# Final layernorm, shared-expert gating and last residual add spread over ScalarE, GpSimd and VectorE

A Trainium2 kernel in raw Bass, reviewed for correctness before it was run.

## The reference

~~~python
import numpy as np
import jax
import jax.numpy as jnp
def _softmax(x, axis=-1):
    return jax.nn.softmax(x, axis=axis)
def _gelu(x):
    return jax.nn.gelu(x, approximate=True)
def _silu(x):
    return jax.nn.silu(x)
def _sigmoid(x):
    return jax.nn.sigmoid(x)
def _layernorm(x, axis=-1, eps=1e-05):
    m = jnp.mean(x, axis=axis, keepdims=True)
    v = jnp.var(x, axis=axis, keepdims=True)
    return (x - m) / jnp.sqrt(v + eps)
def _scatter_add(tgt, idx, src, axis=0):
    return tgt.at[idx].add(src)
def _segment_sum(src, seg, n):
    return jax.ops.segment_sum(src, seg, n)
kernel_name = 'mk_sandwich_d1_jaxref_r4_cadaa4'
def setup_inputs(seed: int=0):
    np.random.seed(seed)
    _w = jnp.asarray
    def _L0_attn_setup():
        import math
        import jax, jax.numpy as jnp
        import numpy as np
        D_MODEL = 512
        NUM_HEADS = 16
        D_HEAD = D_MODEL // NUM_HEADS
        THETA = 10000.0
        def _rope_tables(seq_len, d_head):
            idx = jnp.arange(0, d_head, 2, dtype=jnp.float32)
            inv_freq = THETA ** (-idx / d_head)
            angles = jnp.arange(seq_len, dtype=jnp.float32)[:, None] * inv_freq[None, :]
            return (jnp.cos(angles), jnp.sin(angles))
        def _apply_rope(x, cos, sin):
            B, H, S, d = x.shape
            xp = x.reshape(B, H, S, d // 2, 2)
            xe, xo = (xp[..., 0], xp[..., 1])
            rot = jnp.stack([xe * cos - xo * sin, xe * sin + xo * cos], axis=-1)
            return rot.reshape(B, H, S, d)
        key = jax.random.key(seed)
        k_x, k_q, k_k, k_v, k_o = jax.random.split(key, 5)
        std = math.sqrt(2.0 / (D_MODEL + D_MODEL))
        x = jax.random.normal(k_x, (4, 512, D_MODEL), dtype=jnp.float32)
        Wq = jax.random.normal(k_q, (D_MODEL, D_MODEL), dtype=jnp.float32) * std
        Wk = jax.random.normal(k_k, (D_MODEL, D_MODEL), dtype=jnp.float32) * std
        Wv = jax.random.normal(k_v, (D_MODEL, D_MODEL), dtype=jnp.float32) * std
        Wo = jax.random.normal(k_o, (D_MODEL, D_MODEL), dtype=jnp.float32) * std
        return {'x': x, 'Wq': Wq, 'Wk': Wk, 'Wv': Wv, 'Wo': Wo}
    _L0_attn_in = _L0_attn_setup()
    def _L0_ffn_setup():
        import jax, jax.numpy as jnp
        import numpy as np
        E = 64
        K = 8
        D = 512
        F = 128
        FS = 128
        key = jax.random.key(seed)
        ks = jax.random.split(key, 9)
        s = 0.02
        return {'x': jax.random.normal(ks[0], (2, 256, D), jnp.float32), 'router_w': jax.random.normal(ks[1], (E, D), jnp.float32) * s, 'Wg': jax.random.normal(ks[2], (E, F, D), jnp.float32) * s, 'Wu': jax.random.normal(ks[3], (E, F, D), jnp.float32) * s, 'Wd': jax.random.normal(ks[4], (E, D, F), jnp.float32) * s, 'Wsg': jax.random.normal(ks[5], (FS, D), jnp.float32) * s, 'Wsu': jax.random.normal(ks[6], (FS, D), jnp.float32) * s, 'Wsd': jax.random.normal(ks[7], (D, FS), jnp.float32) * s, 'Wse': jax.random.normal(ks[8], (1, D), jnp.float32) * s}
    _L0_ffn_in = _L0_ffn_setup()
    _d = {'L0_attn_x': _L0_attn_in['x'], 'L0_attn_Wq': _L0_attn_in['Wq'], 'L0_attn_Wk': _L0_attn_in['Wk'], 'L0_attn_Wv': _L0_attn_in['Wv'], 'L0_attn_Wo': _L0_attn_in['Wo'], 'L0_ffn_router_w': _L0_ffn_in['router_w'], 'L0_ffn_Wg': _L0_ffn_in['Wg'], 'L0_ffn_Wu': _L0_ffn_in['Wu'], 'L0_ffn_Wd': _L0_ffn_in['Wd'], 'L0_ffn_Wsg': _L0_ffn_in['Wsg'], 'L0_ffn_Wsu': _L0_ffn_in['Wsu'], 'L0_ffn_Wsd': _L0_ffn_in['Wsd'], 'L0_ffn_Wse': _L0_ffn_in['Wse']}
    _x0 = _d['L0_attn_x']
    _d['L0_attn_x'] = jax.random.normal(jax.random.fold_in(jax.random.key(seed), 1), (4, 512, 512), dtype=_x0.dtype)
    del _x0
    return _d
def reference(L0_attn_x, L0_attn_Wq, L0_attn_Wk, L0_attn_Wv, L0_attn_Wo, L0_ffn_router_w, L0_ffn_Wg, L0_ffn_Wu, L0_ffn_Wd, L0_ffn_Wsg, L0_ffn_Wsu, L0_ffn_Wsd, L0_ffn_Wse):
    def _L0_attn_ref(x, Wq, Wk, Wv, Wo):
        import math
        import jax, jax.numpy as jnp
        import numpy as np
        D_MODEL = 512
        NUM_HEADS = 16
        D_HEAD = D_MODEL // NUM_HEADS
        THETA = 10000.0
        def _rope_tables(seq_len, d_head):
            idx = jnp.arange(0, d_head, 2, dtype=jnp.float32)
            inv_freq = THETA ** (-idx / d_head)
            angles = jnp.arange(seq_len, dtype=jnp.float32)[:, None] * inv_freq[None, :]
            return (jnp.cos(angles), jnp.sin(angles))
        def _apply_rope(x, cos, sin):
            B, H, S, d = x.shape
            xp = x.reshape(B, H, S, d // 2, 2)
            xe, xo = (xp[..., 0], xp[..., 1])
            rot = jnp.stack([xe * cos - xo * sin, xe * sin + xo * cos], axis=-1)
            return rot.reshape(B, H, S, d)
        B, S, D = x.shape
        H, dh = (NUM_HEADS, D_HEAD)
        def proj(W):
            y = jnp.einsum('bsi,oi->bso', x, W)
            return y.reshape(B, S, H, dh).transpose(0, 2, 1, 3)
        q, k, v = (proj(Wq), proj(Wk), proj(Wv))
        cos, sin = _rope_tables(S, dh)
        q = _apply_rope(q, cos, sin)
        k = _apply_rope(k, cos, sin)
        scores = jnp.einsum('bhqd,bhkd->bhqk', q.astype(jnp.float32), k.astype(jnp.float32)) / math.sqrt(dh)
        causal = jnp.tril(jnp.ones((S, S), dtype=bool))
        scores = jnp.where(causal, scores, jnp.finfo(jnp.float32).min)
        probs = jax.nn.softmax(scores, axis=-1).astype(v.dtype)
        attn = jnp.einsum('bhqk,bhkd->bhqd', probs, v)
        attn = attn.transpose(0, 2, 1, 3).reshape(B, S, D)
        return jnp.einsum('bsi,oi->bso', attn, Wo)
    def _L0_ffn_ref(x, router_w, Wg, Wu, Wd, Wsg, Wsu, Wsd, Wse):
        import jax, jax.numpy as jnp
        import numpy as np
        E = 64
        K = 8
        D = 512
        F = 128
        FS = 128
        B, S, _ = x.shape
        T = B * S
        xt = x.reshape(T, D)
        logits = xt @ router_w.T
        probs = jax.nn.softmax(logits.astype(jnp.float32), axis=-1)
        top_w, top_i = jax.lax.top_k(probs, K)
        top_w = top_w / jnp.sum(top_w, axis=-1, keepdims=True)
        comb = jnp.zeros((T, E), jnp.float32)
        comb = comb.at[jnp.arange(T)[:, None], top_i].set(top_w)
        comb = comb.astype(x.dtype)
        def step(acc, ws):
            wg_e, wu_e, wd_e, we = ws
            h = jax.nn.silu(xt @ wg_e.T) * (xt @ wu_e.T) @ wd_e.T
            return (acc + we[:, None] * h, None)
        routed, _ = jax.lax.scan(step, jnp.zeros_like(xt), (Wg, Wu, Wd, comb.T))
        shared = jax.nn.silu(xt @ Wsg.T) * (xt @ Wsu.T) @ Wsd.T
        shared = jax.nn.sigmoid(xt @ Wse.T) * shared
        return (routed + shared).reshape(B, S, D)
    x = L0_attn_x
    x = x + _layernorm(_L0_attn_ref(_layernorm(x, axis=-1), L0_attn_Wq, L0_attn_Wk, L0_attn_Wv, L0_attn_Wo), axis=-1)
    x = x + _layernorm(_L0_ffn_ref(_layernorm(x, axis=-1), L0_ffn_router_w, L0_ffn_Wg, L0_ffn_Wu, L0_ffn_Wd, L0_ffn_Wsg, L0_ffn_Wsu, L0_ffn_Wsd, L0_ffn_Wse), axis=-1)
    return x
_drawn_inputs = setup_inputs
def setup_inputs(seed=0):
    import zlib
    import numpy as np
    out = dict(_drawn_inputs(seed))
    spreads = {}
    factors = {}
    for name, (base, spread) in spreads.items():
        noise = np.random.default_rng([zlib.crc32(name.encode()), seed]).standard_normal(out[name].shape)
        drawn = base * np.exp(spread * noise) if base else spread * noise
        out[name] = jnp.asarray(drawn.astype(out[name].dtype))
    for name, factor in factors.items():
        out[name] = (out[name] * factor).astype(out[name].dtype)
    return out
~~~

## The kernel before

This version passed the check below.

Parts that the change does not touch are left out, as marked.

~~~python
from contextlib import ExitStack
import numpy as np
import concourse.bass as bass
from concourse import mybir
FP32 = mybir.dt.float32
FP16 = mybir.dt.float16
INT32 = mybir.dt.int32
ACT = mybir.ActivationFunctionType
ALU = mybir.AluOpType
AX = mybir.AxisListType
P = 128
B, S, D = 4, 512, 512
H, DH = 16, 32
E, K, F = 64, 8, 128
THETA = 10000.0
EPS = 1e-5
TB = S // P
TILES = B * TB
DC = D // P
HG = P // DH
G = H // HG
QKV = 3 * P
UNITS = H * TB
GU = UNITS // G
GATEUP = 2 * F
MASKED = -1.0e38
SCALE = float(DH) ** -0.5
WCOLS = DC * GATEUP + D
NW = 8
XROW = D + E
HIGH = (B * S * K + E * (P - 1)) // P + 1
RING = 8
STEPS = {"proj": (0, 4, 8, 12), "qkt": (4, 8, 12, 15)}
LAST_STEPS = {"xt": (0, 2, 4, 6), "proj": (2, 5, 8, 11), "qkt": (7, 9, 12, 15)}
FIRST_STEPS = [("xt", 0), ("xt", 1), ("proj", 0), ("xt", 2), ("proj", 1), ("xt", 3), ("proj", 2), ("qkt", 0),
               ("proj", 3), ("qkt", 1), ("qkt", 2), ("qkt", 3)]
NORM_X_AT = (2 * GU + 13, 2 * GU + 15, 3 * GU + 1, 3 * GU + 3)
def misc_steps(g, s, last):
    if g == G - 1 and last:
        return []
    steps = STEPS if g < G - 1 else LAST_STEPS
    return [(kind, t) for t in range(TB) for kind in steps if steps[kind][t] == s]
def sandwich_kernel(nc, x, wqkv, wo, router, experts, rope, mask, headmask, ident, before, ones, upto, below,
                    steps, count, token, out):
    ctx = ExitStack()
    with ctx:
        def sb(name, shape, dtype=FP32):
            return ctx.enter_context(nc.sbuf_tensor(name, shape, dtype))
        def sem(name):
            return ctx.enter_context(nc.semaphore(name))
        x_sb = sb("x_sb", [P, TILES, D])
        attn_t = sb("attn_t", [P, TILES, G, P])
        x2_t = sb("x2_t", [P, DC, B * S])
# ... lines 54 to 68 left out
        stats = sb("stats", [P, TILES, 6])
        moments = sb("moments", [P, TILES, 2])
        rstd = sb("rstd", [P, TILES])
        small = sb("small", [P, 4, 8])
        top = sb("top", [P, TILES, K])
# ... lines 74 to 127 left out
        x2_rows = nc.dram_tensor("x2_rows", (B * S, XROW), FP32).ap()
        sum_rows = [nc.dram_tensor(f"sum_rows{p}", (B * S, D), FP32).ap() for p in range(2)]
        ps = ctx.enter_context(nc.psum_tensor("ps", [P, 8, 512], FP32))
# ... lines 131 to 135 left out
        NIN = 15
# ... lines 137 to 159 left out
        s_attn = sem("s_attn")
        s_own = sem("s_own")
        s_y_ps = sem("s_y_ps")
        s_var = sem("s_var")
        s_sq = sem("s_sq")
        s_stat = sem("s_stat")
        s_x1 = sem("s_x1")
        s_x2 = sem("s_x2")
        s_x2t_ps = sem("s_x2t_ps")
        s_x2t = sem("s_x2t")
        s_log_ps = sem("s_log_ps")
        s_log = sem("s_log")
        s_zero = sem("s_zero")
        s_neg = sem("s_neg")
        s_e1 = sem("s_e1")
        s_route = sem("s_route")
        s_comb = sem("s_comb")
        s_cnt_ps = sem("s_cnt_ps")
        s_cnt = sem("s_cnt")
        s_ends_ps = sem("s_ends_ps")
        s_slots_ps = sem("s_slots_ps")
        s_slots = sem("s_slots")
        s_row_ps = sem("s_row_ps")
        s_tables = sem("s_tables")
        s_high = sem("s_high")
        s_one_used = sem("s_one_used")
        s_table_ps = sem("s_table_ps")
        s_table = sem("s_table")
        s_sgu = sem("s_sgu")
        s_silu = sem("s_silu")
        s_up = sem("s_up")
# ... lines 191 to 193 left out
        s_sdn = sem("s_sdn")
        s_sy = sem("s_sy")
        s_ready = sem("s_ready")
        s_idx = sem("s_idx")
        s_weight = sem("s_weight")
        s_issue = sem("s_issue")
        s_xg_ps = sem("s_xg_ps")
        s_xg = sem("s_xg")
        s_gu = sem("s_gu")
        s_gate = sem("s_gate")
        s_hid = sem("s_hid")
        s_ht_ps = sem("s_ht_ps")
        s_ht = sem("s_ht")
        s_dn = sem("s_dn")
        s_y = sem("s_y")
        s_sum = sem("s_sum")
        s_lnb = sem("s_lnb")
        s_lnf = sem("s_lnf")
        s_lnd = sem("s_lnd")
        s_norm = sem("s_norm")
        s_fin = sem("s_fin")
        s_out = sem("s_out")
        s_x2d = [sem(f"s_x2d{p}") for p in range(2)]
        s_tok = sem("s_tok")
        s_combd = sem("s_combd")
        s_wl = [sem(f"s_wl{r}") for r in range(NW)]
        s_ws = sem("s_ws")
        s_gather = [sem(f"s_gather{p}") for p in range(2)]
        s_scatter = [sem(f"s_scatter{p}") for p in range(2)]
        s_sums = [sem(f"s_sums{p}") for p in range(4)]
        block = ctx.enter_context(nc.Block())
        x_v = x.rearrange("(t p) d -> p t d", p=P)
        out_v = out.rearrange("(t p) d -> p t d", p=P)
        sums_v = [r.rearrange("(t p) d -> p t d", p=P) for r in sum_rows]
        x2_v = x2_rows.rearrange("(t p) d -> p t d", p=P)
        LOADS = [(ident_sb[:, :], ident), (rope_sb[:, :, :], rope), (hmask_sb[:, :], headmask),
                 (mask_sb[:, :], mask), (wo_sb[:, :, :], wo), (router_sb[:, :, :], router),
# ... lines 231 to 243 left out
        def _(sp):
            sp.dma_start(x_sb[:, 0:TB, :], x_v[:, 0:TB, :]).then_inc(s_xin[0], 16)
            sp.dma_start(ident_sb[:, :], ident).then_inc(s_in[I_IDENT], 16)
            sp.dma_start(wqkv_sb[:, :, 0, :], wqkv[:, :, 0, :]).then_inc(s_in[I_WQKV0], 16)
# ... lines 248 to 250 left out
            for b in range(1, B):
                sp.dma_start(x_sb[:, b * TB:(b + 1) * TB, :], x_v[:, b * TB:(b + 1) * TB, :]).then_inc(s_xin[b], 16)
            for i in range(I_WO, len(LOADS)):
                sp.dma_start(*LOADS[i]).then_inc(s_in[i], 16)
# ... lines 255 to 270 left out
            with sp.Fori(0, E // NW - 1) as j:
                for r in range(NW):
                    end = sp.value_load(ends_i[0:1, bass.ts(j * NW + r, 1)], min_val=1, max_val=HIGH)
                    sp.wait_ge(s_dn, end)
                    sp.dma_start(w_ring[:, r, :], experts[j * NW + (r + NW)]).then_inc(s_wl[r], 16)
                    if r >= 2:
                        sp.wait_ge(s_wl[r - 2], (j + 2) * 16)
                        sp.sem_inc(s_ready, 1)
                for r in range(NW - 2, NW):
                    sp.wait_ge(s_wl[r], (j + 2) * 16)
                    sp.sem_inc(s_ready, 1)
            pairs = sp.value_load(pairs_i[0:1, 1:2], min_val=HIGH // 2 - TILES * 2, max_val=HIGH // 2 - 1)
            for p in range(2):
                sp.wait_ge(s_scatter[p], (pairs + (3 - p)) * 16)
            for b in range(B):
                if b >= 2:
                    sp.wait_ge(s_sum, (b - 1) * TB)
                for p in range(2):
                    sp.dma_start(sums[:, b % 2, p, :, :], sums_v[p][:, b * TB:(b + 1) * TB, :]).then_inc(s_sums[b], 16)
            for i in range(TILES):
                sp.wait_ge(s_fin, i + 1)
                sp.dma_start(out_v[:, i, :], x_sb[:, i, :]).then_inc(s_out, 16)
            sp.wait_ge(s_out, 16 * TILES)
        @block.gpsimd
        def _(pool):
            def rope_group_tile(i4, g, t):
                n = (i4 + g) * TB + t
                src = qkv[:, g % 2, t, 0:2 * P]
                pair = src.rearrange("p (h j e) -> p h j e", h=2 * HG, e=2)
                sin_pair = rope_sin[:, :].rearrange("p (h j e) -> p h j e", h=2 * HG, e=2)
                heads = src.rearrange("p (h d) -> p h d", h=2 * HG)
                cos = rope_sb[:, t, 0:DH].rearrange("p (o d) -> p o d", o=1).broadcast_to([P, 2 * HG, DH])
                nsin = rope_sb[:, t, DH:DH + 16].rearrange("p (o d) -> p o d", o=1).broadcast_to([P, 2 * HG, 16])
                psin = rope_sb[:, t, DH + 16:DH + 32].rearrange("p (o d) -> p o d", o=1).broadcast_to([P, 2 * HG, 16])
                pool.wait_ge(s_qkv, n + 1)
                pool.tensor_tensor(out=rope_cos[:, :].rearrange("p (h d) -> p h d", h=2 * HG), in0=heads,
                                   in1=cos, op=ALU.mult).then_inc(s_rtmp, 1)
                pool.tensor_tensor(out=sin_pair[:, :, :, 0], in0=pair[:, :, :, 1], in1=nsin,
                                   op=ALU.mult).then_inc(s_rtmp, 1)
                pool.tensor_tensor(out=sin_pair[:, :, :, 1], in0=pair[:, :, :, 0], in1=psin,
                                   op=ALU.mult).then_inc(s_rtmp, 1)
                pool.wait_ge(s_rtmp, (n + 1) * 3)
                pool.tensor_tensor(out=roped[:, t % 2, :], in0=rope_cos[:, :], in1=rope_sin[:, :],
                                   op=ALU.add).then_inc(s_rope, 1)
                pool.wait_ge(s_rope, n + 1)
            pool.memset(zeros, 0.0).then_inc(s_zero, 1)
# ... lines 317 to 333 left out
            for i in range(TILES):
                pool.wait_ge(s_stat, i + 1)
                pool.tensor_tensor(out=x_sb[:, i, :], in0=x_sb[:, i, :], in1=delta[:, i % 2, :],
                                   op=ALU.add).then_inc(s_x1, 1)
            for i in range(TILES):
                pool.wait_ge(s_up, i + 1)
                if i >= 2:
                    pool.wait_ge(s_sht, i - 1)
                pool.tensor_tensor(out=hidden[:, i % 2, :], in0=gate[:, i % 2, :], in1=up_s[:, i % 2, :],
                                   op=ALU.mult).then_inc(s_shid, 1)
            def gather(p):
                pool.indirect_dma_start(rows[:, p, :], None, x2_rows,
                                        bass.IndirectOffsetOnAxis(ap=idx[:, p, 0:1], axis=0)).then_inc(s_gather[p], 16)
            def scatter(p):
                pool.indirect_dma_start(sum_rows[p], bass.IndirectOffsetOnAxis(ap=idx[:, p, 1:2], axis=0), y_sb[:, p, :],
                                        None, bounds_check=last_row, oob_is_err=False,
                                        compute_op=ALU.add).then_inc(s_scatter[p], 16)
            last_row = pool.to_reg(B * S - 1)
            for p in range(2):
# ... lines 353 to 365 left out
                for p in range(2):
                    t = j * 2 + (p + 2)
                    pool.wait_ge(s_idx, t + 3)
                    pool.wait_ge(s_xg_ps, t + 1)
                    pool.wait_ge(s_weight, t + 1)
                    pool.sem_inc(s_issue, 1)
                    gather(p)
                    pool.wait_ge(s_y, t - 1)
                    pool.sem_inc(s_issue, 1)
                    scatter(p)
            pool.wait_ge(s_y, pairs * 2 + 1)
            pool.sem_inc(s_issue, 1)
            scatter(0)
            for p in range(2):
                pool.wait_ge(s_gather[p], (pairs + 2) * 16)
            for i in range(TILES):
                pool.wait_ge(s_norm, i + 1)
                pool.tensor_tensor(out=x_sb[:, i, :], in0=x_sb[:, i, :], in1=y_shared[:, i, :],
                                   op=ALU.add).then_inc(s_fin, 1)
        @block.scalar
        def _(act):
            def root(first, last, k):
                act.wait_ge(s_ln, k)
                act.activation(rstd[:, first * TB:last * TB], moments[:, first * TB:last * TB, 1],
                               ACT.Sqrt).then_inc(s_std, 1)
            root(0, 1, 1)
            def evac_xt(b4, t):
                act.wait_ge(s_xt_ps, b4 + t + 1)
                act.activation(x_t[:, :, bass.ts(t, P)], turn_bank.rearrange("p (c n) -> p c n", c=DC),
                               ACT.Copy).then_inc(s_xt, 1)
            def evac_qkv(i4, g, t):
                n = (i4 + g) * TB + t
                act.wait_ge(s_qkv_ps, n + 1)
                act.activation(qkv[:, g % 2, t, :], qkv_bank[:, 0:QKV], ACT.Copy).then_inc(s_qkv, 1)
            for kind, t in FIRST_STEPS:
                if kind == "xt":
# ... lines 402 to 405 left out
            def exp(b, u):
                act.wait_ge(s_masked, b * UNITS + (u + 1))
                n = (u % GU // HG + 1) * P
                act.activation(probs[:, u % 4, 0:n], s_bank[u % 3][:, 0:n], ACT.Exp, bias=neg_max[:, u % 4:u % 4 + 1],
                               scale=-1.0, accum_out=den[:, u % 4:u % 4 + 1]).then_inc(s_exp, 1)
            def evac_pt(b, u):
                qt = u % GU // HG
                act.wait_ge(s_turned, b * UNITS + (u + 1))
                act.activation(probs_t[:, u % 8, 0:qt + 1, :],
                               pt_bank[u % 2].rearrange("p (k n) -> p k n", k=TB)[:, 0:qt + 1, :],
                               ACT.Copy).then_inc(s_pt, 1)
            def evac_attn(b, n):
                g, qt = divmod(n, TB)
                act.wait_ge(s_av, b * (G * TB) + (n + 1))
                act.activation(attn_t[:, b * TB + qt, g, :], av_bank[:, 0:P], ACT.Copy).then_inc(s_attn, 1)
            def batch(b, last):
                for u in range(3):
# ... lines 423 to 437 left out
            for i in range(TILES + 5):
# ... lines 439 to 448 left out
                if 4 <= i < TILES + 4:
                    k = i - 4
                    act.wait_ge(s_x2t_ps, k + 1)
                    act.activation(x2_t[:, :, bass.ts(k, P)], ps[:, 2 + k % 2, :].rearrange("p (c n) -> p c n", c=DC),
                                   ACT.Copy).then_inc(s_x2t, 1)
                if i >= 5:
                    k = i - 5
                    act.wait_ge(s_log_ps, k + 1)
                    act.activation(logits[:, k, :], ps[:, 4 + k % 2, 0:E + 1], ACT.Copy).then_inc(s_log, 1)
            act.wait_ge(s_neg, 1)
            for i in range(TILES):
                act.activation(prob_e[:, i, :], logits[:, i, 0:E], ACT.Exp, bias=rt[:, 0, i:i + 1],
                               accum_out=rt[:, 1, i:i + 1]).then_inc(s_e1, 1)
            act.activation(rt[:, 4, :], logits[:, :, E], ACT.Exp, scale=-1.0).then_inc(s_e1, 1)
            for i in range(TILES + 1):
                if i < TILES:
                    act.wait_ge(s_sgu, i + 1)
                    if i >= 2:
                        act.wait_ge(s_shid, i - 1)
                    act.activation(gate[:, i % 2, :], ps[:, 2 + i % 2, 0:F], ACT.Silu).then_inc(s_silu, 1)
                    act.activation(up_s[:, i % 2, :], ps[:, 2 + i % 2, F:GATEUP], ACT.Copy).then_inc(s_up, 1)
                if i >= 1:
                    k = i - 1
                    act.wait_ge(s_sht, k + 1)
                    act.activation(hidden_t[:, k % 2, :], ps[:, 4, 0:P], ACT.Copy).then_inc(s_shte, 1)
                    act.wait_ge(s_sdn, k + 1)
                    act.activation(y_shared[:, k, :], ps[:, 5, :], ACT.Copy).then_inc(s_sy, 1)
            act.wait_ge(s_tables, 4)
            pairs = act.value_load(pairs_i[0:1, 1:2], min_val=HIGH // 2 - TILES * 2, max_val=HIGH // 2 - 1)
            def turned(t, p):
                need = act.value_load(weights_i[0:1, bass.ts(t, 1)], min_val=1, max_val=E)
                act.wait_ge(s_ready, need)
                act.wait_ge(s_xg_ps, t + 1)
                act.activation(rows_t[:, p, :, :], ps[:, p, :].rearrange("p (c n) -> p c n", c=DC),
                               ACT.Copy).then_inc(s_xg, 1)
            def silu(t, p):
                act.wait_ge(s_gu, t + 1)
                act.activation(gate[:, p, :], ps[:, 2 + p, 0:F], ACT.Silu).then_inc(s_gate, 1)
            turned(0, 0)
            silu(0, 0)
            turned(1, 1)
            with act.Fori(0, pairs) as j:
                for p in range(2):
                    t = j * 2 + (p + 1)
                    silu(t, (p + 1) % 2)
                    turned(t + 1, p)
            act.preload_act_table(ACT.Sqrt)
            for b in range(B):
                act.wait_ge(s_lnb, b + 1)
                act.activation(rstd[:, bass.ts(b, TB)], moments[:, bass.ts(b, TB), 1], ACT.Sqrt).then_inc(s_lnf, 1)
        @block.tensor
        def _(pe):
            def xt(b4, t):
                pe.wait_ge(s_xn, b4 + t + 1)
                if t == 0 and not isinstance(b4, int):
                    pe.wait_ge(s_qkt, b4 * G)
                elif t > 0:
                    pe.wait_ge(s_xt, b4 + t)
                for c in range(DC):
                    mm = pe.transpose(turn_bank[:, bass.ts(c, P)], xn[:, t % 2, bass.ts(c, P)], ident_sb[:, :])
                mm.then_inc(s_xt_ps, 1)
            def proj(i4, g, t, after_xt=None):
                if after_xt is not None:
                    pe.wait_ge(s_xt, after_xt + t + 1)
                n = (i4 + g) * TB + t
                if not (isinstance(n, int) and n == 0):
                    pe.wait_ge(s_qkv, n)
                for c in range(DC):
                    mm = pe.matmul(qkv_bank[:, 0:QKV], x_t[:, c, bass.ts(t, P)], wqkv_sb[:, c, g % G, :],
                                   start=(c == 0), stop=(c == DC - 1))
                mm.then_inc(s_qkv_ps, 1)
            def qkt(i4, g, t, after_xt=None):
                n = (i4 + g) * TB + t
                pe.wait_ge(s_rope, n + 1)
                if after_xt is not None:
                    pe.wait_ge(s_xt, after_xt)
                elif not (isinstance(n, int) and n == 0):
                    pe.wait_ge(s_qkt, n)
                for c in range(2):
                    mm = pe.transpose(turn_bank[:, bass.ts(c, P)], roped[:, t % 2, bass.ts(c, P)], ident_sb[:, :])
                mm.then_inc(s_qkt_ps, 1)
            pe.wait_ge(s_in[I_IDENT], 16)
# ... lines 531 to 632 left out
            def shared_down(i):
                pe.wait_ge(s_shte, i + 1)
                if i >= 1:
                    pe.wait_ge(s_sy, i)
                pe.matmul(ps[:, 5, :], hidden_t[:, i % 2, :], w_ring[:, NW - 1, DC * GATEUP:WCOLS],
                          start=True, stop=True).then_inc(s_sdn, 1)
# ... lines 639 to 727 left out
        def _(dve):
            def moments_of_input(first, last):
                done, n, k = 2 * first * TB, (last - first) * TB, 2 * min(first, 1)
                for b in range(first, last):
                    dve.wait_ge(s_xin[b], 16)
                    for t in range(b * TB, (b + 1) * TB):
                        dve.bn_stats(stats[:, t, :], x_sb[:, t, :]).then_inc(s_moments, 1)
                dve.wait_ge(s_moments, done + n)
                for t in range(first * TB, last * TB):
                    dve.bn_aggr(moments[:, t, :], stats[:, t, :]).then_inc(s_moments, 1)
                dve.wait_ge(s_moments, done + 2 * n)
                variances = moments[:, first * TB:last * TB, 1]
                dve.tensor_scalar(variances, variances, EPS, None, ALU.add).then_inc(s_ln, 1)
                dve.wait_ge(s_std, k // 2 + 1)
                roots = rstd[:, first * TB:last * TB]
                dve.reciprocal(roots, roots).then_inc(s_ln, 1)
                dve.wait_ge(s_ln, k + 2)
            moments_of_input(0, 1)
            def norm_x(b4, t, first=False):
# ... lines 747 to 749 left out
                dve.tensor_scalar(xn[:, t % 2, :], _row(x_sb, m),
                                  _col2(moments, m, 0), _col(rstd, m), ALU.subtract, ALU.mult).then_inc(s_xn, 1)
            def _row(t, m):
                return t[:, m, :]
# ... lines 754 to 757 left out
            def take_qkt(i4, g, t):
# ... lines 759 to 762 left out
                hm = hmask_sb[:, :].rearrange("p (h o) -> p h o", o=1).broadcast_to([P, HG, P])
                dve.tensor_tensor(out=q_pad[:, g % 2, :, bass.ts(t, P)], in0=q, in1=hm, op=ALU.mult).then_inc(s_qkt, 1)
            dve.wait_ge(s_in[I_HMASK], 16)
            for t in range(TB):
# ... lines 767 to 778 left out
            def normed(b, u):
                k, n = u % 4, (u % GU // HG + 1) * P
                dve.wait_ge(s_exp, b * UNITS + (u + 1))
                dve.reciprocal(rden[:, k:k + 1], den[:, k:k + 1]).then_inc(s_recip, 1)
                dve.wait_ge(s_recip, b * UNITS + (u + 1))
                dve.tensor_scalar(probs[:, k, 0:n], probs[:, k, 0:n], rden[:, k:k + 1], None, ALU.mult).then_inc(s_probs, 1)
            def batch(b, last):
                for u in range(3):
# ... lines 787 to 802 left out
            own = [1]
            def step(ins):
                own[0] += 1
                ins.then_inc(s_own, 1)
# ... lines 807 to 811 left out
            for i in range(TILES + 3):
# ... lines 813 to 824 left out
                if 0 <= b < TILES:
                    dve.wait_ge(s_own, inverse_b)
                    dve.tensor_scalar(delta[:, b % 2, :], ps[:, b % 2, :], small_b[:, 0:1], small_b[:, 3:4],
                                      ALU.subtract, ALU.mult).then_inc(s_stat, 1)
                if a < TILES:
                    dve.wait_ge(s_own, moments_done)
                    dve.tensor_scalar(small_a[:, 1:2], small_a[:, 1:2], EPS, None, ALU.add).then_inc(s_var, 1)
                if 0 <= c < TILES:
                    small_c = small[:, c % 4, :]
                    dve.wait_ge(s_sq, residual_roots(c))
                    inverse_c = mark(dve.reciprocal(small_c[:, 7:8], small_c[:, 6:7]))
                if 0 <= r < TILES:
                    dve.wait_ge(s_x1, r + 1)
                    stats_done = mark(dve.bn_stats(stats[:, r, :], x_sb[:, r, :]))
                if 0 <= c < TILES:
                    dve.wait_ge(s_own, inverse_c)
                    if c >= 2:
                        dve.wait_ge(s_x2d[c % 2], 16 * (c // 2))
                        dve.wait_ge(s_x2t_ps, c - 1)
                    dve.tensor_scalar(xn[:, c % 2, :], x_sb[:, c, :], small_c[:, 4:5], small_c[:, 7:8],
                                      ALU.subtract, ALU.mult).then_inc(s_x2, 1)
                if 0 <= r < TILES:
                    small_r = small[:, r % 4, :]
                    dve.wait_ge(s_own, stats_done)
                    step(dve.bn_aggr(small_r[:, 4:6], stats[:, r, :]))
                    dve.tensor_scalar(small_r[:, 5:6], small_r[:, 5:6], EPS, None, ALU.add).then_inc(s_var, 1)
            dve.wait_ge(s_log, TILES)
            step(dve.tensor_reduce(rt[:, 0, :], logits[:, :, 0:E], AX.X, ALU.max))
            dve.tensor_scalar(rt[:, 0, :], rt[:, 0, :], -1.0, None, ALU.mult).then_inc(s_neg, 1)
            dve.memset(earlier[:, 0, :], 0.0).then_inc(s_own, 1)
            own[0] += 1
            dve.wait_ge(s_e1, TILES + 1)
            step(dve.reciprocal(rt[:, 2, :], rt[:, 1, :]))
            def per_tile(a):
                return a.rearrange("p (t o) -> p t o", o=1).broadcast_to([P, TILES, E])
            step(dve.tensor_tensor(out=prob_e, in0=prob_e, in1=per_tile(rt[:, 2, :]), op=ALU.mult))
            for i in range(TILES):
                dve.max(top[:, i, :], prob_e[:, i, :]).then_inc(s_own, 1)
            own[0] += TILES
            dve.wait_ge(s_own, own[0])
            for i in range(TILES):
                dve.match_replace(prob_r[:, i, :], top[:, i, :], prob_e[:, i, :], -1.0).then_inc(s_own, 1)
            own[0] += TILES
            dve.wait_ge(s_own, own[0])
            step(dve.tensor_scalar(chosen, prob_r, -1.0, None, ALU.is_equal))
            for i in range(TILES):
                ins = dve.tensor_tensor(out=earlier[:, i + 1, :], in0=earlier[:, i, :], in1=chosen[:, i, :], op=ALU.add)
                if i < TILES - 1:
                    step(ins)
            ins.then_inc(s_route, 1)
            step(dve.tensor_reduce(rt[:, 3, :], top[:, :, :], AX.X, ALU.add))
            step(dve.reciprocal(rt[:, 3, :], rt[:, 3, :]))
            step(dve.tensor_tensor(out=prob_e, in0=prob_e, in1=chosen, op=ALU.mult))
            dve.tensor_tensor(out=prob_e, in0=prob_e, in1=per_tile(rt[:, 3, :]), op=ALU.mult).then_inc(s_comb, 1)
            step(dve.tensor_scalar(rt[:, 4, :], rt[:, 4, :], 1.0, None, ALU.add))
            step(dve.reciprocal(rt[:, 4, :], rt[:, 4, :]))
            dve.wait_ge(s_cnt_ps, 1)
            dve.wait_ge(s_in[I_STEPS], 16)
            dve.wait_ge(s_in[I_ONES], 16)
            dve.wait_ge(s_in[I_TOKEN], 16)
            step(dve.tensor_copy(n_col[:, 0:1], ps[0:E, 7, 0:1]))
            step(dve.tensor_scalar(n_cmp[:, :], steps_sb[:, :], n_col[:, 0:1], None, ALU.is_lt))
            step(dve.tensor_reduce(n_col[:, 1:2], n_cmp[:, :], AX.X, ALU.add))
            step(dve.tensor_scalar(n_col[:, 1:2], n_col[:, 1:2], 1.0, None, ALU.max))
            dve.tensor_scalar(n_rep, ones_sb[0:E, :], n_col[:, 1:2], None, ALU.mult).then_inc(s_cnt, 1)
            dve.wait_ge(s_ends_ps, 1)
            dve.tensor_copy(n_col[:, 2:3], ps[0:E, 7, 8:9]).then_inc(s_own, 1)
            dve.tensor_scalar(ends_i[:, :], ps[0:1, 7, 16:16 + E], 1.0, None, ALU.add).then_inc(s_tables, 1)
            own[0] += 1
            step(dve.tensor_copy(pairs_i[:, 0:1], ps[0:1, 7, 15 + E:16 + E]))
            dve.tensor_scalar(past_end, count_sb[0:E, :], n_col[:, 2:3], None, ALU.is_ge).then_inc(s_cnt, 1)
            dve.tensor_scalar(pairs_i[:, 1:2], pairs_i[:, 0:1], 1, None, ALU.logical_shift_right).then_inc(s_tables, 1)
            dve.wait_ge(s_slots_ps, 1)
            for half in range(2):
                dve.scalar_tensor_tensor(out=slots[:, 8 * half:8 * half + 8, :],
                                         in0=ps[:, half, :].rearrange("p (t e) -> p t e", e=E), scalar=1.0,
                                         in1=chosen[:, 8 * half:8 * half + 8, :], op0=ALU.add,
                                         op1=ALU.mult).then_inc(s_own, 1)
            own[0] += 2
            dve.wait_ge(s_own, own[0])
# ... lines 905 to 907 left out
            dve.wait_ge(s_own, own[0])
            step(dve.tensor_scalar(slot_i[:, :, :], slot_f[:, :, :], -1.0, None, ALU.add))
            dve.tensor_scalar(part_i[:, 0], slot_i[:, :, :], P - 1, None, ALU.bitwise_and).then_inc(s_own, 1)
            dve.tensor_scalar(part_i[:, 1], slot_i[:, :, :], 7, None, ALU.logical_shift_right).then_inc(s_own, 1)
# ... lines 912 to 916 left out
            step(dve.tensor_scalar(col_i[:, :], tile_expert, float(E - 1), None, ALU.min))
            dve.tensor_scalar(weights_i[:, :], tile_expert, float(E - 1), 1.0, ALU.min, ALU.add).then_inc(s_tables, 1)
            two_by_two = col_i[:, :].rearrange("o (j k) -> o j k", k=2)
            step(dve.tensor_scalar(ring_i[:, :, 0:2], two_by_two, NW - 1, None, ALU.bitwise_and))
# ... lines 921 to 924 left out
            for m in range(TILES * K):
# ... lines 926 to 929 left out
                dve.tensor_scalar(high_1[:, m % RING, :], count_h[:, :], part_f[:, 1, t, k:k + 1], token_sb[:, t:t + 1],
                                  ALU.is_equal, ALU.mult).then_inc(s_high, 1)
            dve.wait_ge(s_one_used, TILES * K)
            step(dve.tensor_copy(table_f, ps[:, 6, 0:HIGH]))
# ... lines 934 to 941 left out
            def stage_gather(t, p):
                dve.tensor_scalar(idx[:, p, 0:1], token_i[:, bass.ts(t, 1)], B * S - 1, None, ALU.min).then_inc(s_idx, 1)
            def expert_of(t):
                return dve.value_load(col_i[0:1, bass.ts(t, 1)], min_val=0, max_val=E - 1)
            def weight(t, p, r, col):
                dve.wait_ge(s_gather[p], r)
                dve.tensor_scalar(wcol[:, p:p + 1], rows[:, p, D:XROW][:, bass.ts(col, 1)], 1.0, None,
                                  ALU.mult).then_inc(s_weight, 1)
            def hide(t, p):
                dve.wait_ge(s_gate, t + 1)
                dve.wait_ge(s_weight, t + 1)
                dve.scalar_tensor_tensor(out=hidden[:, p, :], in0=gate[:, p, :], scalar=wcol[:, p:p + 1],
                                         in1=ps[:, 2 + p, F:GATEUP], op0=ALU.mult, op1=ALU.mult).then_inc(s_hid, 1)
            def take_y(t, p, r):
                dve.wait_ge(s_dn, t + 2)
                dve.wait_ge(s_scatter[p], r)
                dve.tensor_scalar(idx[:, p, 1:2], token_i[:, bass.ts(t, 1)], 0, None, ALU.add)
                dve.tensor_scalar(y_sb[:, p, :], ps[:, 5 + p, :], 1.0, None, ALU.mult).then_inc(s_y, 1)
            def take_hidden(t, p):
                dve.wait_ge(s_ht_ps, t + 1)
                dve.tensor_scalar(hidden_t[:, p, :], ps[:, 4, 0:P], 1.0, None, ALU.mult).then_inc(s_ht, 1)
            stage_gather(0, 0)
            stage_gather(1, 1)
# ... lines 965 to 969 left out
            take_hidden(0, 0)
            with dve.Fori(0, pairs) as j:
                for p in range(2):
                    t = j * 2 + (p + 1)
                    col = expert_of(t + 1)
                    hide(t, 1 - p)
                    dve.wait_ge(s_hid, t)
                    weight(t + 1, p, (j + 2) * 16, col)
                    take_y(t - 1, p, (j + 2) * 16)
                    stage_gather(t + 3, p)
                    take_hidden(t, 1 - p)
            take_y(pairs * 2, 0, (pairs + 2) * 16)
            def gather_sum(i):
                y = y_shared[:, i, :]
                b, t = divmod(i, TB)
                step(dve.scalar_tensor_tensor(out=y, in0=y, scalar=rt[:, 4, i:i + 1], in1=sums[:, b % 2, 0, t, :],
                                              op0=ALU.mult, op1=ALU.add))
                dve.tensor_tensor(out=y, in0=y, in1=sums[:, b % 2, 1, t, :], op=ALU.add).then_inc(s_sum, 1)
            def last_norm(b):
                dve.wait_ge(s_lnf, b + 1)
                step(dve.reciprocal(rstd[:, bass.ts(b, TB)], rstd[:, bass.ts(b, TB)]))
                for i in range(b * TB, (b + 1) * TB):
                    dve.tensor_scalar(y_shared[:, i, :], y_shared[:, i, :], moments[:, i, 0:1], rstd[:, i:i + 1],
                                      ALU.subtract, ALU.mult).then_inc(s_norm, 1)
            dve.wait_ge(s_sy, TILES)
            for b in range(B):
                dve.wait_ge(s_sums[b], 32)
                for i in range(b * TB, (b + 1) * TB):
                    gather_sum(i)
                dve.wait_ge(s_sum, (b + 1) * TB)
                for i in range(b * TB, (b + 1) * TB):
                    dve.bn_stats(stats[:, i, :], y_shared[:, i, :]).then_inc(s_own, 1)
                own[0] += TB
                dve.wait_ge(s_own, own[0])
                for i in range(b * TB, (b + 1) * TB):
                    dve.bn_aggr(moments[:, i, :], stats[:, i, :]).then_inc(s_own, 1)
                own[0] += TB
                dve.wait_ge(s_own, own[0])
                mv = moments[:, bass.ts(b, TB), 1]
                dve.tensor_scalar(mv, mv, EPS, None, ALU.add).then_inc(s_lnb, 1)
                if b >= 1:
                    last_norm(b - 1)
            last_norm(B - 1)
def _constants():
    idx = np.arange(0, DH, 2, dtype=np.float32)
    inv_freq = (np.float32(THETA) ** (-idx / np.float32(DH))).astype(np.float32)
    angles = np.arange(S, dtype=np.float32)[:, None] * inv_freq[None, :]
    cos, sin = np.cos(angles).astype(np.float32), np.sin(angles).astype(np.float32)
    rope = np.concatenate([np.repeat(cos, 2, axis=1), -sin, sin], axis=1)
    rope = np.ascontiguousarray(rope.reshape(TB, P, 2 * DH).transpose(1, 0, 2))
    mask = np.zeros((P, S), np.float32)
    mask[:, S - P:] = np.where(np.arange(P)[None, :] > np.arange(P)[:, None], MASKED, 0.0)
    headmask = (np.arange(P)[:, None] // DH == np.arange(HG)[None, :]).astype(np.float32)
    p = np.arange(P)
    e = np.arange(E)
    tables = {
        "rope": rope, "mask": mask, "headmask": headmask, "ident": np.eye(P),
        "before": p[:, None] < p[None, :],
# ... lines 1028 to 1035 left out
def kernel(L0_attn_x, L0_attn_Wq, L0_attn_Wk, L0_attn_Wv, L0_attn_Wo, L0_ffn_router_w, L0_ffn_Wg, L0_ffn_Wu,
# ... lines 1037 to 1058 left out
    args = [nc.dram_tensor(n, a.shape, mybir.dt.from_np(a.dtype), kind="ExternalInput").ap() for n, a in arrays.items()]
    out = nc.dram_tensor("out", (B * S, D), FP32, kind="ExternalOutput").ap()
# ... lines 1061 to 1064 left out
~~~

## The change

The tail of the kernel is rebalanced to take work off VectorE. The shared expert's sigmoid is computed earlier, so ScalarE can apply it as a per-row scale while it evacuates `y_shared` from PSUM, and `gather_sum` becomes two plain adds. The last normalization becomes one ScalarE pass per tile, `Identity(y * rstd - mean * rstd)`, with VectorE preparing only the per-row scale and bias. The final residual adds are split: GpSimd takes most tiles, and VectorE takes tiles 13 and 15 once its own work is done.

~~~diff
--- before.py
+++ after.py
@@ -33,8 +33,10 @@
 STEPS = {"proj": (0, 4, 8, 12), "qkt": (4, 8, 12, 15)}
 LAST_STEPS = {"xt": (0, 2, 4, 6), "proj": (2, 5, 8, 11), "qkt": (7, 9, 12, 15)}
 FIRST_STEPS = [("xt", 0), ("xt", 1), ("proj", 0), ("xt", 2), ("proj", 1), ("xt", 3), ("proj", 2), ("qkt", 0),
                ("proj", 3), ("qkt", 1), ("qkt", 2), ("qkt", 3)]
+LAST_ON_DVE = (TILES - 3, TILES - 1)
+LAST_ON_POOL = tuple(i for i in range(TILES) if i not in LAST_ON_DVE)
 NORM_X_AT = (2 * GU + 13, 2 * GU + 15, 3 * GU + 1, 3 * GU + 3)
 def misc_steps(g, s, last):
     if g == G - 1 and last:
         return []
@@ -171,8 +173,9 @@
         s_log = sem("s_log")
         s_zero = sem("s_zero")
         s_neg = sem("s_neg")
         s_e1 = sem("s_e1")
+        s_sigmoid = sem("s_sigmoid")
         s_route = sem("s_route")
         s_comb = sem("s_comb")
         s_cnt_ps = sem("s_cnt_ps")
         s_cnt = sem("s_cnt")
@@ -211,8 +214,9 @@
         s_lnf = sem("s_lnf")
         s_lnd = sem("s_lnd")
         s_norm = sem("s_norm")
         s_fin = sem("s_fin")
+        s_fin_dve = sem("s_fin_dve")
         s_out = sem("s_out")
         s_x2d = [sem(f"s_x2d{p}") for p in range(2)]
         s_tok = sem("s_tok")
         s_combd = sem("s_combd")
@@ -287,9 +291,12 @@
                     sp.wait_ge(s_sum, (b - 1) * TB)
                 for p in range(2):
                     sp.dma_start(sums[:, b % 2, p, :, :], sums_v[p][:, b * TB:(b + 1) * TB, :]).then_inc(s_sums[b], 16)
             for i in range(TILES):
-                sp.wait_ge(s_fin, i + 1)
+                if i in LAST_ON_POOL:
+                    sp.wait_ge(s_fin, LAST_ON_POOL.index(i) + 1)
+                else:
+                    sp.wait_ge(s_fin_dve, LAST_ON_DVE.index(i) + 1)
                 sp.dma_start(out_v[:, i, :], x_sb[:, i, :]).then_inc(s_out, 16)
             sp.wait_ge(s_out, 16 * TILES)
         @block.gpsimd
         def _(pool):
@@ -377,9 +384,9 @@
             pool.sem_inc(s_issue, 1)
             scatter(0)
             for p in range(2):
                 pool.wait_ge(s_gather[p], (pairs + 2) * 16)
-            for i in range(TILES):
+            for i in LAST_ON_POOL:
                 pool.wait_ge(s_norm, i + 1)
                 pool.tensor_tensor(out=x_sb[:, i, :], in0=x_sb[:, i, :], in1=y_shared[:, i, :],
                                    op=ALU.add).then_inc(s_fin, 1)
         @block.scalar
@@ -471,9 +478,11 @@
                     k = i - 1
                     act.wait_ge(s_sht, k + 1)
                     act.activation(hidden_t[:, k % 2, :], ps[:, 4, 0:P], ACT.Copy).then_inc(s_shte, 1)
                     act.wait_ge(s_sdn, k + 1)
-                    act.activation(y_shared[:, k, :], ps[:, 5, :], ACT.Copy).then_inc(s_sy, 1)
+                    if k == 0:
+                        act.wait_ge(s_sigmoid, 1)
+                    act.activation(y_shared[:, k, :], ps[:, 5, :], ACT.Copy, scale=rt[:, 4, k:k + 1]).then_inc(s_sy, 1)
             act.wait_ge(s_tables, 4)
             pairs = act.value_load(pairs_i[0:1, 1:2], min_val=HIGH // 2 - TILES * 2, max_val=HIGH // 2 - 1)
             def turned(t, p):
                 need = act.value_load(weights_i[0:1, bass.ts(t, 1)], min_val=1, max_val=E)
@@ -495,8 +504,12 @@
             act.preload_act_table(ACT.Sqrt)
             for b in range(B):
                 act.wait_ge(s_lnb, b + 1)
                 act.activation(rstd[:, bass.ts(b, TB)], moments[:, bass.ts(b, TB), 1], ACT.Sqrt).then_inc(s_lnf, 1)
+                act.wait_ge(s_lnd, b + 1)
+                for i in range(b * TB, (b + 1) * TB):
+                    act.activation(y_shared[:, i, :], y_shared[:, i, :], ACT.Identity, bias=moments[:, i, 0:1],
+                                   scale=rstd[:, i:i + 1]).then_inc(s_norm, 1)
         @block.tensor
         def _(pe):
             def xt(b4, t):
                 pe.wait_ge(s_xn, b4 + t + 1)
@@ -854,8 +867,10 @@
             dve.memset(earlier[:, 0, :], 0.0).then_inc(s_own, 1)
             own[0] += 1
             dve.wait_ge(s_e1, TILES + 1)
             step(dve.reciprocal(rt[:, 2, :], rt[:, 1, :]))
+            step(dve.tensor_scalar(rt[:, 4, :], rt[:, 4, :], 1.0, None, ALU.add))
+            dve.reciprocal(rt[:, 4, :], rt[:, 4, :]).then_inc(s_sigmoid, 1)
             def per_tile(a):
                 return a.rearrange("p (t o) -> p t o", o=1).broadcast_to([P, TILES, E])
             step(dve.tensor_tensor(out=prob_e, in0=prob_e, in1=per_tile(rt[:, 2, :]), op=ALU.mult))
             for i in range(TILES):
@@ -875,10 +890,8 @@
             step(dve.tensor_reduce(rt[:, 3, :], top[:, :, :], AX.X, ALU.add))
             step(dve.reciprocal(rt[:, 3, :], rt[:, 3, :]))
             step(dve.tensor_tensor(out=prob_e, in0=prob_e, in1=chosen, op=ALU.mult))
             dve.tensor_tensor(out=prob_e, in0=prob_e, in1=per_tile(rt[:, 3, :]), op=ALU.mult).then_inc(s_comb, 1)
-            step(dve.tensor_scalar(rt[:, 4, :], rt[:, 4, :], 1.0, None, ALU.add))
-            step(dve.reciprocal(rt[:, 4, :], rt[:, 4, :]))
             dve.wait_ge(s_cnt_ps, 1)
             dve.wait_ge(s_in[I_STEPS], 16)
             dve.wait_ge(s_in[I_ONES], 16)
             dve.wait_ge(s_in[I_TOKEN], 16)
@@ -981,22 +994,23 @@
             take_y(pairs * 2, 0, (pairs + 2) * 16)
             def gather_sum(i):
                 y = y_shared[:, i, :]
                 b, t = divmod(i, TB)
-                step(dve.scalar_tensor_tensor(out=y, in0=y, scalar=rt[:, 4, i:i + 1], in1=sums[:, b % 2, 0, t, :],
-                                              op0=ALU.mult, op1=ALU.add))
+                step(dve.tensor_tensor(out=y, in0=y, in1=sums[:, b % 2, 0, t, :], op=ALU.add))
                 dve.tensor_tensor(out=y, in0=y, in1=sums[:, b % 2, 1, t, :], op=ALU.add).then_inc(s_sum, 1)
-            def last_norm(b):
+            def last_scales(b):
                 dve.wait_ge(s_lnf, b + 1)
-                step(dve.reciprocal(rstd[:, bass.ts(b, TB)], rstd[:, bass.ts(b, TB)]))
-                for i in range(b * TB, (b + 1) * TB):
-                    dve.tensor_scalar(y_shared[:, i, :], y_shared[:, i, :], moments[:, i, 0:1], rstd[:, i:i + 1],
-                                      ALU.subtract, ALU.mult).then_inc(s_norm, 1)
+                roots, means = rstd[:, bass.ts(b, TB)], moments[:, bass.ts(b, TB), 0]
+                step(dve.reciprocal(roots, roots))
+                dve.scalar_tensor_tensor(out=means, in0=means, scalar=-1.0, in1=roots, op0=ALU.mult,
+                                         op1=ALU.mult).then_inc(s_lnd, 1)
             dve.wait_ge(s_sy, TILES)
             for b in range(B):
                 dve.wait_ge(s_sums[b], 32)
-                for i in range(b * TB, (b + 1) * TB):
-                    gather_sum(i)
+                for t in range(TB):
+                    gather_sum(b * TB + t)
+                    if t == 0 and b >= 1:
+                        last_scales(b - 1)
                 dve.wait_ge(s_sum, (b + 1) * TB)
                 for i in range(b * TB, (b + 1) * TB):
                     dve.bn_stats(stats[:, i, :], y_shared[:, i, :]).then_inc(s_own, 1)
                 own[0] += TB
@@ -1004,13 +1018,15 @@
                 for i in range(b * TB, (b + 1) * TB):
                     dve.bn_aggr(moments[:, i, :], stats[:, i, :]).then_inc(s_own, 1)
                 own[0] += TB
                 dve.wait_ge(s_own, own[0])
-                mv = moments[:, bass.ts(b, TB), 1]
-                dve.tensor_scalar(mv, mv, EPS, None, ALU.add).then_inc(s_lnb, 1)
-                if b >= 1:
-                    last_norm(b - 1)
-            last_norm(B - 1)
+                variances = moments[:, bass.ts(b, TB), 1]
+                dve.tensor_scalar(variances, variances, EPS, None, ALU.add).then_inc(s_lnb, 1)
+            last_scales(B - 1)
+            for i in LAST_ON_DVE:
+                dve.wait_ge(s_norm, i + 1)
+                dve.tensor_tensor(out=x_sb[:, i, :], in0=x_sb[:, i, :], in1=y_shared[:, i, :],
+                                  op=ALU.add).then_inc(s_fin_dve, 1)
 def _constants():
     idx = np.arange(0, DH, 2, dtype=np.float32)
     inv_freq = (np.float32(THETA) ** (-idx / np.float32(DH))).astype(np.float32)
     angles = np.arange(S, dtype=np.float32)[:, None] * inv_freq[None, :]
~~~

## The check

The check is the build for the chip, then a run in the instruction-level simulator with its race detector on. The run must end, and the outputs must be finite and agree with the reference within bounds. The ways it can end:

A. it passes
B. a data race: two accesses to the same memory (SBUF, PSUM or DRAM) that nothing orders, a PSUM bank conflict among them
C. a semaphore race: a wait that different increments can meet, or an increment or clear that is not ordered with a wait and can change what the wait sees
D. deadlock or hang: instructions wait on each other for ever, whether the build finds the cycle, the simulator stops, or the run times out
E. NaN or inf turns up in an output or on the way
F. wrong values: finite, but they differ from the reference by more than the check allows
G. a read of memory that was never written or still holds another tile's data, or an access out of bounds
H. the build refuses the kernel: no space, an operand or instruction that the hardware rules do not allow, or a check of the builder such as low-precision accumulation
I. the chip stops the program with an error

## The review, before the run

**Sigmoid column, `rt[:, 4, :]`.**
- ScalarE writes exp(-logit) as increment 17 of `s_e1`, and VectorE waits `dve.wait_ge(s_e1, TILES + 1)` before the moved code.
- The add of 1.0 goes through `step`, which by its use elsewhere waits on `s_own` (its body is partly hidden). The reciprocal then raises `s_sigmoid`.
- ScalarE waits `s_sigmoid >= 1` at k == 0, before any scaled copy. Later k follow in program order.
- No VectorE instruction touches column 4 afterwards, since `gather_sum` dropped its scalar. Writes to `rt[:, 3, :]` are on other bytes.
- There is no cycle. To reach `s_sigmoid`, VectorE needs only `s_log` and `s_e1`, both raised by ScalarE before the shared-expert loop.

**Scale and bias for the last norm.**
- For batch b, VectorE adds EPS and raises `s_lnb`. ScalarE takes the root into `rstd` and raises `s_lnf`.
- `last_scales(b)` waits `s_lnf >= b + 1` and inverts `rstd` under `step`. It then writes -mean * rstd over the means and raises `s_lnd`.
- The same-engine read of `roots` after the reciprocal is covered by `step`. The Trainium skill's VectorE page says the DRAIN alone would not make it safe.
- ScalarE reads both columns after `act.wait_ge(s_lnd, b + 1)`. The root has finished reading the variances by then.
- Meanwhile VectorE writes `moments` and `stats` only for the next batch, at disjoint indices.

**`y_shared`.**
- VectorE's second add raises `s_sum`, and VectorE waits `(b + 1) * TB`. The `bn_stats` reads are waited through `s_own` before `s_lnb`.
- ScalarE's in-place Identity therefore follows these VectorE accesses to that batch. Concurrent `gather_sum` calls are on later batches.

**Interleaving and deadlock.**
- `last_scales(b - 1)` now sits after the first `gather_sum` of batch b. It needs root b-1, which needs `s_lnb >= b`, raised at the end of trip b-1.
- ScalarE must first finish the norms of b-2, which need `s_lnd >= b - 1`, raised inside trip b-1. The chain goes backwards only.
- The last batch is closed by `last_scales(B - 1)`, so `s_lnd` reaches 4 for four waits.
- The `sums` ring is unchanged: SP reloads a slot after `s_sum >= (b - 1) * TB`.

**Final adds and output.**
- `LAST_ON_DVE` is (13, 15), and `LAST_ON_POOL` is 0..12 and 14, which is 14 tiles.
- ScalarE raises `s_norm` 16 times in tile order, so waits of `i + 1` on either engine name the right tile.
- SP waits `s_fin` 1..13 for tiles 0..12 and 14 for tile 14, and `s_fin_dve` 1 and 2 for tiles 13 and 15. `s_out` still ends at 256.
- VectorE's write of `x_sb[:, 13, :]` follows GpSimd's earlier write through `s_x1`. It follows VectorE's own earlier reads through `s_x2`, the transposes and `s_log`. No tile is written by both engines.

**Semaphores.** Two names are added. The visible list has about 77, plus about 40 in hidden lines, below the 256 on the core, of which some are reserved. `s_lnd` was already declared. No visible earlier code uses it, and a hidden use would disturb the count.

**Operands.** ACTIVATE computes func(scale * in + bias) and takes [128,1] pointers for either, by the skill's ScalarE page. `Identity` carries the pointer bias. `Copy` carries only a pointer scale, reading PSUM and writing fp32 SBUF. The same page says copy and identity are in every table set, so the preloaded Sqrt set serves the tail. `means` is a [P, 4] view with step 2, matching `roots` in shape.

**Numerics.** y * rstd - mean * rstd equals (y - mean) * rstd. In fp32 it loses accuracy only if the mean dwarfs the deviation, which is not expected for this output. The sigmoid gates the shared term alone, before the routed sums are added, as in the reference.

**Least trusted place.** The `Copy` activation with `scale=rt[:, 4, k:k + 1]` deserves the least trust: its legality rests on the builder, and no visible earlier line uses that form.

Chances: A 90%, B 2%, C 1%, D 1%, E 0.5%, F 2%, G 0.5%, H 2.5%, I 0.5%.

Forecast: A.

## The result

The version passed the check.

## Which parts matter

Each of these was run through the same check:

- the change without its part at lines 381 to 475 (from `for i in range(TILES):`) of the kernel before: failed with a data race ("RaceCondition: Single-core race (core 0) / READ(x_sb) without proper synchronization with prior op WRITE(x_sb) which is DVE instruction #2745, but this READ is only synchronized with DVE instructions through #2744. / Prior Instruction I-7569 : DVE TensorTensor wait:S[s_norm]>=14 out=[dt.float32@x_sb_set+6656:[[8192, 128], [1, 512]]] in=[dt.float32@x_sb_set+6656:[[8192, 128], [1, 512]], dt.float32@attn_t_set+6656:[[8192, 128], [1, 512]]] op=AluOpType.add  update:S[s_fin_dve]++1")

## Why

**One owner per tile in the last add.** This is the place a run decides. `LAST_ON_DVE = (TILES - 3, TILES - 1)` is (13, 15), and `for i in LAST_ON_POOL:` gives GpSimd the other 14 tiles. Both engines wait only `s_norm >= i + 1`, which orders them after ScalarE's normalization and not against each other. Nothing else orders their adds on one tile, so exclusive ownership is what keeps the two engines' in-place adds from racing with each other.

The run without the part at lines 381 to 475 put GpSimd back on all 16 tiles. The detector reported "READ(x_sb) without proper synchronization with prior op WRITE(x_sb)". The earlier write it names is VectorE's add with `wait:S[s_norm]>=14` at offset 6656, which is 13 * 512, so i = 13.

The message does not name the reader. By the code it is most likely GpSimd's add on the same tile, because SP's output DMA, which reads tile 13, waits `s_fin_dve` >= 1, the increment that write raises.

That slip would also have shifted the output counts. SP waits `LAST_ON_POOL.index(14) + 1` = 14 on `s_fin` for tile 14. With GpSimd on every tile, its fourteenth increment belongs to tile 13, so SP could start too early. The reported race is not this one, and no run shows it.

**Which semaphore SP waits on.** In the passing version `s_fin` counts 14 and `s_fin_dve` counts 2. Each engine increments in the order of its own tuple, so `index(i) + 1` names the right tile. Keeping `sp.wait_ge(s_fin, i + 1)` would have asked for 16 increments where only 14 come, and SP would never pass (not run).

**Scale and bias for the last norm.** VectorE inverts `roots` under `step`, then writes `-mean * rstd` over the means and raises `s_lnd`. ScalarE waits `act.wait_ge(s_lnd, b + 1)` before it reads either column. Without that wait, the Identity pass could read a root not yet inverted or a mean not yet folded (not run). ACTIVATE adds its bias, so `scalar=-1.0` supplies the minus sign in y * rstd - mean * rstd.

**Interleaving.** `last_scales(b - 1)` runs inside trip b, after `gather_sum(b * TB)`. It needs `s_lnf >= b`, raised by ScalarE after `s_lnb >= b`, which VectorE raised at the end of trip b - 1. ScalarE's norms of batch b - 2 need `s_lnd >= b - 1`, raised inside trip b - 1. Each of these waits looks back in VectorE's order, and the final `last_scales(B - 1)` brings `s_lnd` to 4. Dropping that call would leave ScalarE's last wait unmet (not run).

**Sigmoid.** The add and reciprocal on `rt[:, 4, :]` moved to just after `dve.wait_ge(s_e1, TILES + 1)`, whose last increment is ScalarE's write of that column. ScalarE waits `s_sigmoid` at k == 0 before its first scaled copy. VectorE needs nothing from the shared-expert loop to get there, so no cycle forms. The scale is applied before the routed sums are added, as the reference does.

**What is not settled.** The removed part spans both the GpSimd loop and the scaled ScalarE copy. That version also lacked the sigmoid scale, but the run ended with the race, so it says nothing about the scale or the `s_sigmoid` wait alone. No run removes the `s_lnd` chain. The tool text shows `y_shared` as `attn_t_set` memory; the lines that declare this are left out, so the first `y_shared` write's order against the attention reads was not traced here. The pass covers it.

## On a chip

The simulator's pass leaves open whether the split gains time, because VectorE's adds have two SBUF inputs and GpSimd's adds read SBUF. The Trainium skill's "SBUF — State Buffer" says such a pair contends for a shared port under an exclusive lock, so adds that overlap may take turns instead of running side by side; no run above shows timing.

## The review in hindsight

The forecast of A was right. The step that the extra run bears on was the count under "Final adds and output", which ends "No tile is written by both engines". The run with GpSimd back on all tiles failed with a race on tile 13, so that line, read as a claim about the final adds, is a condition the change needs.

The review put the least trust in the `Copy` activation with a pointer scale. The pass shows that the form builds and gives values within bounds, so the doubt was reasonable but harmless. The one place a run broke was the tile split, which the review had closed by counting. It could have said that `s_norm` does not order the two adders against each other, which is why the split must be exclusive.

## What to carry to other kernels

When a loop of in-place updates is split between two engines, list the indices each engine owns and show that the lists are disjoint and complete. A shared wait on the producer, here `s_norm`, orders neither engine against the other: the run with one tile list left whole failed with a race. Then recount the consumer's waits, since each engine's semaphore now counts only its own tiles.
